# A change to a kernel

A Trainium2 kernel in raw Bass. Each change is traced through the code before it is run; then its result is given, and at the end why.

## The inputs

From the reference program:

~~~python
kernel_name = 'mk_lm_tower_d2_tok_ids768_r4_53eee7'
~~~

The reference program's inputs, by name, type and shape:

~~~text
x: int32 [16, 128]
mask_BS_i1_0: int32 [16, 128]
L0_tok_tok_table: float32 [30522, 192]
L0_tok_seg_table: float32 [2, 192]
L0_tok_pos_table: float32 [128, 192]
L0_tok_gamma: float32 [192]
L0_tok_beta: float32 [192]
L0_attn_w_norm1: float32 [192]
L0_attn_W_in: float32 [384, 192]
L0_attn_W_gate: float32 [384, 192]
L0_attn_W_xproj: float32 [128, 384]
L0_attn_W_dt: float32 [384, 96]
L0_attn_b_dt: float32 [384]
L0_attn_A_log: float32 [384, 16]
L0_attn_D_skip: float32 [384]
L0_attn_W_out: float32 [192, 384]
L0_attn_w_ffn_norm: float32 [192]
L0_attn_W_up: float32 [512, 192]
L0_attn_W_gate_ffn: float32 [512, 192]
L0_attn_W_down: float32 [192, 512]
L0_ffn_W1: float32 [8, 768, 192]
L0_ffn_b1: float32 [8, 768]
L0_ffn_W2: float32 [8, 192, 768]
L0_ffn_b2: float32 [8, 192]
L0_ffn_Wr1: float32 [192, 192]
L0_ffn_br1: float32 [192]
L0_ffn_Wr2: float32 [8, 192]
L0_ffn_br2: float32 [8]
L1_attn_c_attn_w: float32 [192, 576]
L1_attn_c_attn_b: float32 [576]
L1_attn_c_proj_w: float32 [192, 192]
L1_attn_c_proj_b: float32 [192]
L1_ffn_gate_w: float32 [16, 192]
L1_ffn_w1: float32 [16, 512, 192]
L1_ffn_w2: float32 [16, 192, 512]
L1_ffn_w3: float32 [16, 512, 192]
L1_ffn_sw1: float32 [1024, 192]
L1_ffn_sw2: float32 [192, 1024]
L1_ffn_sw3: float32 [1024, 192]
~~~

## The kernel

This version passes the check below. Parts that the changes do not touch are left out, as marked.

~~~python
from contextlib import ExitStack
import concourse.bass as bass
from concourse import mybir
F32 = mybir.dt.float32
I32 = mybir.dt.int32
BF16 = mybir.dt.bfloat16
ACT = mybir.ActivationFunctionType
ALU = mybir.AluOpType
AXX = mybir.AxisListType.X
ds = bass.ds
P = 128
B = 16
D = 192
KH = 96
CT = 4
NCH = B // CT
CN = CT * P
NST = 16
DG = 3
FF0 = 4
E0, E1 = 8, 16
EF0, EF1 = 6, 4
SF = 8
# ... lines 24 to 26 left out
LN_EPS, RMS_EPS = 1e-5, 1e-6
# ... lines 28 to 31 left out
C_ID, C_TRI, C_ONE, C_CAUSAL = 0, 128, 256, 384
# ... lines 33 to 39 left out
V_N1, V_NF, V_BR1, V_BDT, V_DSK, V_BQK, V_ALOG, V_END = 0, 2, 4, 6, 9, 12, 18, 18 + DG * NST
def tower(nc, tok, seg, tok_tab, seg_tab, pos_tab, consts, rows, cols, w_in, w_gate, w_xdt, w_xbc, w_dt, w_out,
          w_up, w_gf, w_down, w_r1, w_r2, w_qk, w_v, w_proj, w_g, w_s1, w_s3, w_s2, e0_in, e0_out, e1_in, e1_out,
          out):
    with ExitStack() as ctx:
        def sb(name, shape, dt=F32):
            return ctx.enter_context(nc.sbuf_tensor(name, shape, dt))
        def sem(name):
            return ctx.enter_context(nc.semaphore(name))
        ps = ctx.enter_context(nc.psum_tensor("ps", [P, 8, 512], F32))
        sorted_rows = [nc.dram_tensor(f"sorted{n}", (nb * P, D), F32, kind="Internal").ap() for n, nb in ((0, NB0), (1, NB1))]
        expert_rows = [nc.dram_tensor(f"expert{n}", (nb * P, D), F32, kind="Internal").ap() for n, nb in ((0, NB0), (1, NB1))]
        h_rows = sb("h_rows", [P, B, D])
        x_rows = sb("x_rows", [P, B, D])
        tok_i = sb("tok_i", [P, B], I32)
        seg_i = sb("seg_i", [P, B], I32)
        cst = sb("cst", [P, C_END])
        row = sb("row", [P, R_END])
# ... lines 58 to 89 stand in the diff
        vh = sb("vh", [P, CT])
# ... lines 91 to 111 stand in the diff
        vr = part(9216, CT * H * (HD + 1)).rearrange("p (t h d) -> p t h d", t=CT, h=H)
        sm = [part(n, H * P).rearrange("p (b a k) -> p b a k", b=4, a=3) for n in (10240, 13824)]
        pT = [part(n, H * P).rearrange("p (h q) -> p h q", h=H) for n in (11776, 15360)]
        rden = part(13312, H)
        smax = part(13328, H)
# ... lines 117 to 125 left out
        sc0 = sc1[:, :, 0:E0]
# ... lines 127 to 130 left out
        ident = cst[:, C_ID:C_ID + P]
        gamma_b = row[:, R_GAM:R_GAM + D].rearrange("p (a d) -> p a d", a=1).broadcast_to((P, CT, D))
        beta_b = row[:, R_BET:R_BET + D].rearrange("p (a d) -> p a d", a=1).broadcast_to((P, CT, D))
        pos_b = pos[:, :].rearrange("p (a d) -> p a d", a=1).broadcast_to((P, CT, D))
        bproj_b = row[:, R_BP:R_BP + D].rearrange("p (a d) -> p a d", a=1).broadcast_to((P, CT, D))
# ... lines 136 to 141 stand in the diff
        s_bb, s_cb, s_bfree, s_cfree = sem("s_bb"), sem("s_cb"), sem("s_bfree"), sem("s_cfree")
        s_decfree, s_cbfree = sem("s_decfree"), sem("s_cbfree")
        s_dec, s_scan, s_cs, s_hc, s_sumd = sem("s_dec"), sem("s_scan"), sem("s_cs"), sem("s_hc"), sem("s_sumd")
        s_y, s_yT, s_op = sem("s_y"), sem("s_yT"), sem("s_op")
        s_hf, s_hfT, s_fT = sem("s_hf"), sem("s_hfT"), sem("s_fT")
        s_gu, s_sl, s_act, s_dn = sem("s_gu"), sem("s_sl"), sem("s_act"), sem("s_dn")
        s_xn, s_xnT, s_rT, s_r1, s_hr, s_sc, s_ch = [sem(n) for n in ("s_xn", "s_xnT", "s_rT", "s_r1", "s_hr", "s_sc", "s_ch")]
        s_mask, s_rank, s_dl, s_ex, s_pos = [[sem(f"{n}{m}") for m in range(2)] for n in ("s_mask", "s_rank", "s_dl", "s_ex", "s_pos")]
        s_scat = [sem(f"s_scat{m}") for m in range(2)]
        s_w1 = [[sem(f"s_w1_{m}{k}") for k in range(2)] for m in range(2)]
        s_w2 = [[sem(f"s_w2_{m}{k}") for k in range(2)] for m in range(2)]
        s_xb = [[sem(f"s_xb_{m}{k}") for k in range(2)] for m in range(2)]
        s_w1f = [[sem(f"s_w1f_{m}{k}") for k in range(2)] for m in range(2)]
        s_w2f = [[sem(f"s_w2f_{m}{k}") for k in range(2)] for m in range(2)]
        s_xbf = [[sem(f"s_xbf_{m}{k}") for k in range(2)] for m in range(2)]
        s_bt, s_bx, s_bh, s_ba, s_by, s_yb, s_bg = [[sem(f"{n}{m}") for m in range(2)] for n in ("s_bt", "s_bx", "s_bh", "s_ba", "s_by", "s_yb", "s_bg")]
        s_ybf = [[sem(f"s_ybf_{m}{k}") for k in range(2)] for m in range(2)]
        s_yo = [[sem(f"s_yo_{m}{k}") for k in range(2)] for m in range(2)]
        s_g = [sem(f"s_g{m}") for m in range(2)]
        t_xn, t_xnT, t_xT, t_qk, t_qkT, t_v, t_vr = [sem(n) for n in ("t_xn", "t_xnT", "t_xT", "t_qk", "t_qkT", "t_v", "t_vr")]
        t_s, t_ms, t_sm, t_p, t_pt, t_pT, t_o, t_or = [sem(n) for n in ("t_s", "t_ms", "t_sm", "t_p", "t_pt", "t_pT", "t_o", "t_or")]
        t_oT, t_oTs, t_pr, t_fn, t_fnT, t_fT = [sem(n) for n in ("t_oT", "t_oTs", "t_pr", "t_fn", "t_fnT", "t_fT")]
        t_rs, t_gu, t_sl, t_act, t_dn, t_ch = [sem(n) for n in ("t_rs", "t_gu", "t_sl", "t_act", "t_dn", "t_ch")]
        s_fin, s_out = sem("s_fin"), sem("s_out")
        ctx.enter_context(nc.allow_non_contiguous_dma("small vectors"))
        block = ctx.enter_context(nc.Block())
        @block.sync
        def _(sp):
# ... lines 170 to 184 stand in the diff
                sp.dma_start(dst, zero.rearrange("p (a c) -> p a c", a=1).broadcast_to((P, nb // 4, 768)))\
                  .then_inc(s_zero, 16)
            def expert_loads(m, nb, t_in, t_out, n_in, n_out):
                sp.wait_ge(s_pos[m], 1)
                sp.wait_ge(s_scat[m], 32 * 16)
                with sp.Fori(0, nb // 2) as i:
                    for k in range(2):
                        sp.wait_ge(s_xbf[m][k], i + 1)
                        sp.nop(nofuse=True)
                        sp.dma_start(xb[k], sorted_rows[m][ds((i * 2 + k) * P, P), :]).then_inc(s_xb[m][k], 16)
                    e = [sp.value_load(eid[0:1, ds(i * 2 + k, 1)], min_val=0, max_val=t_in.shape[0] - 1) for k in range(2)]
                    for k in range(2):
                        sp.wait_ge(s_w1f[m][k], i + 1)
                        sp.nop(nofuse=True)
                        sp.dma_start(ew_in[k][:, 0:n_in], t_in[ds(e[k], 1), :, :].rearrange("a p n -> (a p) n"))\
                          .then_inc(s_w1[m][k], 16)
                    for k in range(2):
                        sp.wait_ge(s_w2f[m][k], i + 1)
# ... lines 203 to 208 stand in the diff
                sp.wait_ge(s_fin, c + 1)
                sp.dma_start(out[c * CT:(c + 1) * CT].rearrange("t p d -> p t d"), h_rows[:, c * CT:(c + 1) * CT, :])\
                  .then_inc(s_out, 16)
            sp.wait_ge(s_out, NCH * 16)
# ... lines 213 to 236 stand in the diff
                for t in range(B):
                    for r in range(2):
                        pool.indirect_dma_start(sorted_rows[m], bass.IndirectOffsetOnAxis(pos_i[:, r, t:t + 1], 0),
                                                x_rows[:, t, :], None).then_inc(s_scat[m], 16)
            def store_blocks(m, nb):
                with pool.Fori(0, nb // 2) as i:
                    for k in range(2):
                        pool.wait_ge(s_yb[m], i * 2 + k + 1)
                        pool.nop(nofuse=True)
                        pool.dma_start(expert_rows[m][ds((i * 2 + k) * P, P), :], yb[k]).then_inc(s_yo[m][k], 16)
# ... lines 247 to 258 left out
            for m, nb in ((0, NB0), (1, NB1)):
                scatter(m)
                store_blocks(m, nb)
# ... lines 262 to 310 stand in the diff
                if m:
                    act.activation(rt(7, B * ne), rt(6, B * ne), ACT.Exp)
                act.drain().then_inc(s_ex[m], 1)
            route_exp(0, E0)
            with act.Fori(0, NB0 // 2) as i:
                for k in range(2):
                    act.wait_ge(s_w2[0][k], i * 16 + 16)
                    act.wait_ge(s_bh[0], i * 2 + k + 1)
                    for f in range(EF0):
                        act.activation(hbT[k][:, f, :], ps[:, 1 + 2 * k + f // 4, (f % 4) * P:(f % 4 + 1) * P], ACT.Relu,
                                       bias=ew_out[k][:, EF0 * D + f:EF0 * D + f + 1])
                    act.drain().then_inc(s_ba[0], 1)
            with act.Fori(0, NCH) as i:
# ... lines 324 to 337 left out
                for f in range(SF):
                    act.wait_ge(t_gu, i * SF + f + 1)
                    act.activation(actT1[:, f, :], ps[:, 2 * (f % 3), :], ACT.Silu).then_inc(t_sl, 1)
# ... lines 341 to 347 left out
        def _(pe):
            def transposes(src, bank):
                for k in range(2):
                    for j in range(CT):
                        last = pe.transpose(ps[0:KH, bank + k, j * P:(j + 1) * P], src[:, j, k * KH:(k + 1) * KH], ident)
                return last
            def accumulate(o, pairs):
                for n, (lhs, rhs) in enumerate(pairs):
                    last = pe.matmul(o, lhs, rhs, start=(n == 0), stop=(n == len(pairs) - 1))
# ... lines 357 to 434 stand in the diff
                pe.matmul(ps[:, 1, 0:B * ne], cst[:, C_ONE:C_ONE + P], rt(2, B * ne), start=True, stop=True).then_inc(s_rank[m], 1)
            def expert_blocks(m, nb, fg, gated):
                for k in range(2):
                    pe.sem_inc(s_xbf[m][k], 1)
                    pe.sem_inc(s_w1f[m][k], 1)
                    pe.sem_inc(s_w2f[m][k], 1)
# ... lines 441 to 447 left out
                def pair(i, more):
                    for k in range(2):
                        pe.wait_ge(s_bx[m], i * 2 + k + 1)
                        pe.wait_ge(s_w1[m][k], i * 16 + 16)
                        for half in range(2 if gated else 1):
                            for f in range(fg):
                                bank = 1 + 2 * k + (half if gated else f // 4)
# ... lines 455 to 524 left out
            def shared_chunk(i):
                pe.wait_ge(t_fn, i + 1)
                transposes(nr, 6).then_inc(t_fnT, 1)
# ... lines 528 to 531 left out
                for f in range(SF):
                    m = slice(f * P, (f + 1) * P)
                    if f >= 3:
                        pe.wait_ge(t_act, i * SF + f - 2)
                    accumulate(ps[:, 2 * (f % 3), :], [(ws1[:, k, m], xT[:, k, :]) for k in range(2)])
                    accumulate(ps[:, 2 * (f % 3) + 1, :], [(ws3[:, k, m], xT[:, k, :]) for k in range(2)]).then_inc(t_gu, 1)
                pe.wait_ge(t_act, i * SF + SF)
# ... lines 539 to 544 stand in the diff
            route_counts(1, E1)
            expert_blocks(1, NB1, EF1, True)
        @block.vector
        def _(ve):
            def rstd(eps, rms):
# ... lines 550 to 568 left out
            def norm(dst, src, eps, rms=False):
                for j in range(CT):
                    ve.bn_stats(st[:, j, :], src[:, j, :])
                ve.drain()
                for j in range(CT):
                    ve.bn_aggr(mv[:, j, :], st[:, j, :])
                ve.drain()
                rstd(eps, rms)
                for j in range(CT):
                    if rms:
                        ve.tensor_scalar(dst[:, j, :], src[:, j, :], yy[:, j:j + 1], None, ALU.mult)
                    else:
                        ve.tensor_scalar(dst[:, j, :], src[:, j, :], mv[:, j, 0:1], yy[:, j:j + 1], ALU.subtract, ALU.mult)
            def rows_of(bank):
                return ps[:, bank:bank + 2, 0:2 * D].rearrange("p b (j d) -> p b j d", j=2)
            def quad(t):
                return t[:, :, :].rearrange("p (b j) d -> p b j d", b=2)
# ... lines 586 to 681 stand in the diff
                def et(n):
                    return rt(n, B * ne).rearrange("p (e t) -> p e t", e=ne)
                def per_tile(ap):
                    return ap.rearrange("p (t a) -> p t a", a=1).broadcast_to((P, B, ne))
# ... lines 686 to 884 left out
def kernel(**inputs):
# ... lines 886 to 928 left out
    named = dict(
        tok=a["x"].T, seg=a["mask_BS_i1_0"].T, tok_tab=a["L0_tok_tok_table"], seg_tab=a["L0_tok_seg_table"],
        pos_tab=a["L0_tok_pos_table"], consts=c, rows=rows, cols=cols,
        w_in=halves(a["L0_attn_W_in"].T), w_gate=halves(a["L0_attn_W_gate"].T),
        w_xdt=groups(wx[:KH].T), w_xbc=groups(np.concatenate([wx[KH:].T] * 3, 1)), w_dt=a["L0_attn_W_dt"].T,
        w_out=groups(a["L0_attn_W_out"].T), w_up=halves(a["L0_attn_W_up"].T), w_gf=halves(a["L0_attn_W_gate_ffn"].T),
        w_down=groups(a["L0_attn_W_down"].T), w_r1=halves(a["L0_ffn_Wr1"].T), w_r2=halves(a["L0_ffn_Wr2"].T),
        w_qk=halves(np.concatenate([strips(wa[:, :D]), strips(wa[:, D:2 * D])], 1)), w_v=halves(wa[:, 2 * D:]),
        w_proj=halves(a["L1_attn_c_proj_w"]), w_g=halves(a["L1_ffn_gate_w"].T),
        w_s1=halves(a["L1_ffn_sw1"].T), w_s3=halves(a["L1_ffn_sw3"].T), w_s2=groups(a["L1_ffn_sw2"].T),
# ... lines 939 to 946 left out
~~~

## The check

Each version is built for the chip and then run in the instruction-level simulator with its race detector on. The run must end, and the outputs must be finite and agree with the reference within bounds. A version can fail by a data race, a semaphore race, a deadlock, NaN or inf, wrong values, a read of memory that it has not written, or a refusal by the build. The simulator fills memory that was never written with NaN and refuses most reads of bytes that still belong to an earlier tile.

## Change 1, to the kernel above

~~~diff
--- before.py
+++ after.py
@@ -58,32 +58,33 @@
         col = sb("col", [P, V_END])
         pos = sb("pos", [P, D])
         sel = sb("sel", [KH, 32], BF16)
-        neg_a = sb("neg_a", [P, DG, NST])
-        diag_d = sb("diag_d", [P, DG, P])
-        win = sb("win", [KH, 2, DG * P])
-        wgate = sb("wgate", [KH, 2, DG * P])
-        wxdt = sb("wxdt", [P, DG, KH])
-        wxbc = sb("wxbc", [P, DG, KH])
-        wdt = sb("wdt", [KH, DG * P])
-        wout = sb("wout", [P, DG, D])
-        wup = sb("wup", [KH, 2, FF0 * P])
-        wgf = sb("wgf", [KH, 2, FF0 * P])
-        wdown = sb("wdown", [P, FF0, D])
-        wr1 = sb("wr1", [KH, 2, D])
+        wreg = sb("wreg", [P, 7936])
+        def carve(shapes):
+            out, at = [], 0
+            for parts, *dims in shapes:
+                n = 1
+                for d in dims:
+                    n *= d
+                ap = wreg[0:parts, at:at + n]
+                out.append(ap.rearrange("p (a b) -> p a b", a=dims[0]) if len(dims) == 2 else ap)
+                at += n
+            return out
+        win, wgate, wxdt, wxbc, wdt, wout, wup, wgf, wdown, wr1, diag_d, neg_a = carve([
+            (KH, 2, DG * P), (KH, 2, DG * P), (P, DG, KH), (P, DG, KH), (KH, DG * P), (P, DG, D), (KH, 2, FF0 * P),
+            (KH, 2, FF0 * P), (P, FF0, D), (KH, 2, D), (P, DG, P), (P, DG, NST)])
+        wqk, wv, wproj, ws1, ws3, ws2 = carve([
+            (KH, 2, 6 * P), (KH, 2, D), (KH, 2, D), (KH, 2, SF * P), (KH, 2, SF * P), (P, SF, D)])
         wr2 = sb("wr2", [KH, 2, E0])
-        wqk = sb("wqk", [KH, 2, 6 * P])
-        wv = sb("wv", [KH, 2, D])
-        wproj = sb("wproj", [KH, 2, D])
         wg = sb("wg", [KH, 2, E1])
-        ws1 = sb("ws1", [KH, 2, SF * P])
-        ws3 = sb("ws3", [KH, 2, SF * P])
-        ws2 = sb("ws2", [P, SF, D])
         ew_in = [sb(f"ew_in{k}", [KH, 2048]) for k in range(2)]
         ew_out = [sb(f"ew_out{k}", [P, EF0 * D + EF0 + D]) for k in range(2)]
         er = sb("er", [P, CT, D])
         mr = sb("mr", [P, CT, D])
         nr = sb("nr", [P, CT, D])
         xT = sb("xT", [KH, 2, CN])
+        erF = sb("erF", [P, CT, D])
+        nrF = sb("nrF", [P, CT, D])
+        xTF = sb("xTF", [KH, 2, CN])
         st = sb("st", [P, CT, 6])
         mv = sb("mv", [P, CT, 2])
         vv = sb("vv", [P, CT])
@@ -91,21 +92,21 @@
         yy = sb("yy", [P, CT])
         tt = sb("tt", [P, CT])
         ti = sb("ti", [P, CT], I32)
-        arena = sb("arena", [P, 12 * 1536])
+        arena = sb("arena", [P, 13 * 1536 + FF0 * CN])
         def part(n, words, parts=P):
             return arena[0:parts, n:n + words]
         def wide(n):
             return part(n * 1536, 1536).rearrange("p (g t) -> p g t", g=DG)
         zT, dtT, uT, tA = wide(0), wide(1), wide(2), wide(3)
-        dec, bxs, hid, hc = [wide(4), wide(5)], [wide(6), wide(7)], [wide(8), wide(9)], [wide(10), wide(11)]
-        tB = wide(8)
-        actT0 = part(8 * 1536, FF0 * CN).rearrange("p (f t) -> p f t", f=FF0)
-        hrT = part(10 * 1536, 2 * CN, KH).rearrange("p (f t) -> p f t", f=2)
+        dec, bxs, hid, hc = [wide(4), wide(5)], wide(6), [wide(7), wide(8)], [wide(9), wide(10)]
+        dtN, yT = wide(11), wide(12)
+        actT0 = part(13 * 1536, FF0 * CN).rearrange("p (f t) -> p f t", f=FF0)
         cs = sb("cs", [P, 2, CN])
-        dti = cs[0:KH, 0, :]
-        bc_r = cs[0:KH, 1, :]
+        dti = xTF[:, 0, :]
+        bc_r = xTF[:, 1, :]
+        bc_b = nrF[0:KH, 0:2, :].rearrange("p j d -> p (j d)").bitcast(BF16)[:, 0:CN]
         bc_p = sb("bc_p", [KH, CN], BF16)
-        bc_b = nr[0:KH, 0:2, :].rearrange("p j d -> p (j d)").bitcast(BF16)[:, 0:CN]
+        bc_n = sb("bc_n", [KH, CN], BF16)
         g1 = part(0, B * D).rearrange("p (t d) -> p t d", t=B)
         g2 = part(B * D, B * D).rearrange("p (t d) -> p t d", t=B)
         qkT = part(6144, 6 * CN).rearrange("p (f t) -> p f t", f=6)
@@ -136,6 +137,7 @@
         s_idx, s_wa, s_wb, s_zero, s_zz = sem("s_idx"), sem("s_wa"), sem("s_wb"), sem("s_zero"), sem("s_zz")
         s_emb = sem("s_emb")
         s_cst, s_neg = sem("s_cst"), sem("s_neg")
+        s_fsum, s_fn, s_femb = sem("s_fsum"), sem("s_fn"), sem("s_femb")
         s_hn, s_hnT, s_xT = sem("s_hn"), sem("s_hnT"), sem("s_xT")
         s_z, s_gate, s_sig, s_zs = sem("s_z"), sem("s_gate"), sem("s_sig"), sem("s_zs")
         s_xd, s_xbc, s_dti, s_bcp, s_dt, s_sp, s_u = [sem(n) for n in ("s_xd", "s_xbc", "s_dti", "s_bcp", "s_dt", "s_sp", "s_u")]
@@ -170,15 +172,13 @@
             sp.dma_start(tok_i[:, :], tok).then_inc(s_idx, 16)
             sp.dma_start(seg_i[:, :], seg).then_inc(s_idx, 16)
             first = [(cst[:, :], consts), (row[:, :], rows.broadcast_to((P, R_END))), (col[:, :], cols), (pos[:, :], pos_tab),
-                     (win[:, :, :], w_in), (wgate[:, :, :], w_gate), (wxdt[:, :, :], w_xdt), (wxbc[:, :, :], w_xbc),
-                     (wdt[:, :], w_dt), (wout[:, :, :], w_out), (wup[:, :, :], w_up), (wgf[:, :, :], w_gf),
-                     (wdown[:, :, :], w_down), (wr1[:, :, :], w_r1), (wr2[:, :, :], w_r2)]
-            later = [(wqk[:, :, :], w_qk), (wv[:, :, :], w_v), (wproj[:, :, :], w_proj), (wg[:, :, :], w_g),
-                     (ws1[:, :, :], w_s1), (ws3[:, :, :], w_s3), (ws2[:, :, :], w_s2)]
+                     (win, w_in), (wgate, w_gate), (wxdt, w_xdt), (wxbc, w_xbc),
+                     (wdt, w_dt), (wout, w_out), (wup, w_up), (wgf, w_gf),
+                     (wdown, w_down), (wr1, w_r1), (wr2[:, :, :], w_r2), (wg[:, :, :], w_g)]
+            later = [(wqk, w_qk), (wv, w_v), (wproj, w_proj),
+                     (ws1, w_s1), (ws3, w_s3), (ws2, w_s2)]
             for dst, src in first:
                 sp.dma_start(dst, src).then_inc(s_wa, 16)
-            for dst, src in later:
-                sp.dma_start(dst, src).then_inc(s_wb, 16)
             sp.wait_ge(s_zz, 1)
             for m, nb in ((0, NB0), (1, NB1)):
                 dst = sorted_rows[m].rearrange("(p n c) d -> p n (c d)", p=P, c=4)
@@ -203,6 +203,9 @@
                         sp.nop(nofuse=True)
                         sp.dma_start(ew_out[k][:, 0:n_out], t_out[ds(e[k], 1), :, :].rearrange("a p n -> (a p) n"))\
                           .then_inc(s_w2[m][k], 16)
+            sp.wait_ge(s_ch, NCH)
+            for dst, src in later:
+                sp.dma_start(dst, src).then_inc(s_wb, 16)
             expert_loads(0, NB0, e0_in, e0_out, 2 * EF0 * P, EF0 * D + EF0 + D)
             expert_loads(1, NB1, e1_in, e1_out, 4 * EF1 * P, EF1 * D)
             for c in range(NCH):
@@ -213,24 +216,48 @@
         @block.gpsimd
         def _(pool):
             pool.wait_ge(s_idx, 32)
-            for c in range(NCH):
+            def embed(c):
                 for t in range(c * CT, (c + 1) * CT):
                     pool.indirect_dma_start(h_rows[:, t, :], None, tok_tab, bass.IndirectOffsetOnAxis(tok_i[:, t:t + 1], 0))\
                         .then_inc(s_emb, 16)
                     pool.indirect_dma_start(x_rows[:, t, :], None, seg_tab, bass.IndirectOffsetOnAxis(seg_i[:, t:t + 1], 0))\
                         .then_inc(s_emb, 16)
                 pool.wait_ge(s_emb, (c + 1) * 2 * CT * 16)
+            def enter_sum(c):
+                pool.tensor_tensor(erF[:, :, :], h_rows[:, ds(c * CT, CT), :], x_rows[:, ds(c * CT, CT), :], ALU.add)
+                pool.drain()
+                pool.tensor_tensor(erF[:, :, :], erF[:, :, :], pos_b, ALU.add)
+                pool.drain().then_inc(s_fsum, 1)
+            def enter_affine(c):
+                pool.wait_ge(s_fn, c + 1)
+                pool.tensor_tensor(erF[:, :, :], erF[:, :, :], gamma_b, ALU.mult)
+                pool.drain()
+                pool.tensor_tensor(erF[:, :, :], erF[:, :, :], beta_b, ALU.add)
+                pool.drain().then_inc(s_femb, 1)
+            def scan_chunk(i, last):
+                for s in range(NST):
+                    k, n = s % 2, i * NST + s
+                    pool.wait_ge(s_scan, n + 1)
+                    pool.wait_ge(s_cs, n + 1)
+                    pool.wait_ge(s_sumd, n + 1)
+                    pool.tensor_tensor(hc[k], hid[k], cs[:, k:k + 1, :].broadcast_to((P, DG, CN)), ALU.mult)\
+                        .then_inc(s_hc, 1)
+                    pool.drain().then_inc(s_cfree, 1)
+                    if not last and s == 0:
+                        enter_sum(i + 1)
+                    if not last and s == 4:
+                        enter_affine(i + 1)
+            embed(0)
+            pool.wait_ge(s_wa, 16 * 16)
+            enter_sum(0)
+            embed(1)
+            enter_affine(0)
+            for c in range(2, NCH):
+                embed(c)
             pool.sem_inc(s_cfree, 2)
-            with pool.Fori(0, NCH) as i:
-                with pool.Fori(0, NST // 2) as q:
-                    for k in range(2):
-                        n = i * NST + q * 2 + k
-                        pool.wait_ge(s_scan, n + 1)
-                        pool.wait_ge(s_cs, n + 1)
-                        pool.wait_ge(s_sumd, n + 1)
-                        pool.tensor_tensor(hc[k], hid[k], cs[:, k:k + 1, :].broadcast_to((P, DG, CN)), ALU.mult)\
-                            .then_inc(s_hc, 1)
-                        pool.drain().then_inc(s_cfree, 1)
+            with pool.Fori(0, NCH - 1) as i:
+                scan_chunk(i, False)
+            scan_chunk(NCH - 1, True)
             def scatter(m):
                 pool.wait_ge(s_zero, 32)
                 pool.wait_ge(s_pos[m], 1)
@@ -262,49 +289,73 @@
                 gather(m, nb)
         @block.scalar
         def _(act):
-            act.wait_ge(s_wa, 15 * 16)
-            act.activation(neg_a[:, :, :], col[:, V_ALOG:V_END].rearrange("p (g s) -> p g s", g=DG), ACT.Exp).then_inc(s_neg, 1)
-            act.sem_inc(s_cbfree, 2)
-            with act.Fori(0, NCH) as i:
+            act.wait_ge(s_wa, 16 * 16)
+            act.activation(neg_a, col[:, V_ALOG:V_END].rearrange("p (g s) -> p g s", g=DG), ACT.Exp).then_inc(s_neg, 1)
+            def enter_gates(c, gs):
+                for g in gs:
+                    act.wait_ge(s_gate, c * DG + g + 1)
+                    act.activation(tA[:, g, :], ps[:, (5, 7, 6)[g], :], ACT.Sigmoid).then_inc(s_sig, 1)
+            def enter_low(c):
+                act.wait_ge(s_xd, c + 1)
+                act.activation(dti, ps[0:KH, 5, :], ACT.Copy).then_inc(s_dti, 1)
+            def enter_softplus(c):
                 for g in range(DG):
-                    act.wait_ge(s_gate, i * DG + g + 1)
-                    act.activation(tA[:, g, :], ps[:, 5 + g, :], ACT.Sigmoid).then_inc(s_sig, 1)
-                act.wait_ge(s_xd, i + 1)
-                act.activation(dti, ps[0:KH, 0, :], ACT.Copy).then_inc(s_dti, 1)
-                for g in range(DG):
-                    act.wait_ge(s_dt, i * DG + g + 1)
+                    act.wait_ge(s_dt, c * DG + g + 1)
                     bdt = col[:, V_BDT + g:V_BDT + g + 1]
                     act.activation(tA[:, g, :], ps[:, 5 + g, :], ACT.Abs, bias=bdt)
-                    act.activation(dtT[:, g, :], ps[:, 5 + g, :], ACT.Relu, bias=bdt)
+                    act.activation(dtN[:, g, :], ps[:, 5 + g, :], ACT.Relu, bias=bdt)
                 act.drain()
-                act.activation(tB, tA, ACT.Exp, scale=-1.0)
+                act.activation(tA, tA, ACT.Exp, scale=-1.0)
                 act.drain()
-                act.activation(tA, tB, ACT.Ln, bias=1.0)
+                act.activation(tA, tA, ACT.Ln, bias=1.0)
                 act.drain().then_inc(s_sp, 1)
+            def leave_silu(c, fs):
+                for f in fs:
+                    act.wait_ge(s_gu, c * FF0 + f + 1)
+                    act.activation(actT0[:, f, :], ps[:, (5, 7, 6, 5)[f], :], ACT.Silu).then_inc(s_sl, 1)
+            def leave_router(c):
+                act.wait_ge(s_r1, c + 1)
+                for k in range(2):
+                    act.activation(xT[:, k, :], ps[0:KH, 5 + k, :], ACT.Relu, bias=col[0:KH, V_BR1 + k:V_BR1 + k + 1])
+                act.drain().then_inc(s_hr, 1)
+            def scan_chunk(i, first, last):
                 act.wait_ge(s_u, i + 1)
-                with act.Fori(0, NST // 2) as q:
-                    for k in range(2):
-                        n = i * NST + q * 2 + k
-                        act.wait_ge(s_decfree, n + 1)
-                        for g in range(DG):
-                            o = dec[k][:, g, :].rearrange("p (b t) -> p b t", b=CT)
-                            s = dtT[:, g, :].rearrange("p (b t) -> p b t", b=CT)
-                            act.activation(o[:, :, 1:P], s[:, :, 1:P], ACT.Exp,
-                                           scale=neg_a[:, g, ds(q * 2 + k, 1)])
-                        act.drain().then_inc(s_dec, 1)
-                        act.wait_ge(s_cb, n + 1)
-                        act.wait_ge(s_cfree, n + 1)
-                        act.activation(cs[:, k, :], ps[:, 5 + k, :], ACT.Copy).then_inc(s_cs, 1)
-                        act.drain().then_inc(s_cbfree, 1)
+                for s in range(NST):
+                    k, n = s % 2, i * NST + s
+                    act.wait_ge(s_decfree, n + 1)
+                    for g in range(DG):
+                        o = dec[k][:, g, :].rearrange("p (b t) -> p b t", b=CT)
+                        t = dtT[:, g, :].rearrange("p (b t) -> p b t", b=CT)
+                        act.activation(o[:, :, 1:P], t[:, :, 1:P], ACT.Exp, scale=neg_a[:, g, s:s + 1])
+                    act.drain().then_inc(s_dec, 1)
+                    act.wait_ge(s_cb, n + 1)
+                    act.wait_ge(s_cfree, n + 1)
+                    act.activation(cs[:, k, :], ps[:, 1, :], ACT.Copy).then_inc(s_cs, 1)
+                    act.drain().then_inc(s_cbfree, 1)
+                    if not first:
+                        if s in (4, 5):
+                            leave_silu(i - 1, ((0, 1), (2, 3))[s - 4])
+                        if s == 9:
+                            leave_router(i - 1)
+                    if not last:
+                        if s == 11:
+                            enter_gates(i + 1, (0, 1, 2))
+                        if s == 13:
+                            enter_low(i + 1)
+                        if s == 15:
+                            enter_softplus(i + 1)
                 act.wait_ge(s_y, i + 1)
-                act.activation(uT, ps[:, 2:5, :], ACT.Copy).then_inc(s_yT, 1)
-                for f in range(FF0):
-                    act.wait_ge(s_gu, i * FF0 + f + 1)
-                    act.activation(actT0[:, f, :], ps[:, 4 + f, :], ACT.Silu).then_inc(s_sl, 1)
-                act.wait_ge(s_r1, i + 1)
-                for k in range(2):
-                    act.activation(hrT[:, k, :], ps[0:KH, k, :], ACT.Relu, bias=col[0:KH, V_BR1 + k:V_BR1 + k + 1])
-                act.drain().then_inc(s_hr, 1)
+                act.activation(yT, ps[:, 2:5, :], ACT.Copy).then_inc(s_yT, 1)
+            act.sem_inc(s_cbfree, 1)
+            enter_gates(0, (0, 1, 2))
+            enter_low(0)
+            enter_softplus(0)
+            scan_chunk(0, True, False)
+            with act.Fori(1, NCH - 1) as i:
+                scan_chunk(i, False, False)
+            scan_chunk(NCH - 1, False, True)
+            leave_silu(NCH - 1, range(FF0))
+            leave_router(NCH - 1)
             def route_exp(m, ne):
                 act.wait_ge(s_dl[m], 1)
                 act.activation(rt(5, B), rt(4, B), ACT.Exp)
@@ -357,78 +408,139 @@
                 return last
             def row_slot(bank, j):
                 return ps[:, bank + j // 2, (j % 2) * D:(j % 2 + 1) * D]
-            pe.wait_ge(s_wa, 15 * 16)
+            pe.wait_ge(s_wa, 16 * 16)
             pe.wait_ge(s_cst, 1)
-            pe.sem_inc(s_sumd, 2)
-            with pe.Fori(0, NCH) as i:
-                pe.wait_ge(s_hn, i + 1)
-                transposes(nr, 0).then_inc(s_hnT, 1)
-                pe.wait_ge(s_xT, i + 1)
-                for g in range(DG):
-                    m = slice(g * P, (g + 1) * P)
-                    accumulate(ps[:, 5 + g, :], [(wgate[:, k, m], xT[:, k, :]) for k in range(2)]).then_inc(s_gate, 1)
-                for g in range(DG):
-                    m = slice(g * P, (g + 1) * P)
-                    last = accumulate(ps[:, 2 + g, :], [(win[:, k, m], xT[:, k, :]) for k in range(2)])
-                last.then_inc(s_z, 1)
-                pe.wait_ge(s_zs, i + 1)
-                accumulate(ps[0:KH, 0, :], [(wxdt[:, g, :], zT[:, g, :]) for g in range(DG)]).then_inc(s_xd, 1)
-                accumulate(ps[0:KH, 1, :], [(wxbc[:, g, :], zT[:, g, :]) for g in range(DG)]).then_inc(s_xbc, 1)
-                pe.wait_ge(s_dti, i + 1)
+            def enter_turn(c):
+                pe.wait_ge(s_hn, c + 1)
+                transposes(nrF, 5).then_inc(s_hnT, 1)
+            def enter_in(c, g):
+                m = slice(g * P, (g + 1) * P)
+                if g == 0:
+                    pe.wait_ge(s_xT, c + 1)
+                if g == 2:
+                    pe.wait_ge(s_zs, c * DG + 1)
+                accumulate(ps[:, (5, 7, 6)[g], :], [(wgate[:, k, m], xTF[:, k, :]) for k in range(2)]).then_inc(s_gate, 1)
+                if g:
+                    pe.wait_ge(s_sig, c * DG + g)
+                accumulate(ps[:, (6, 5, 7)[g], :], [(win[:, k, m], xTF[:, k, :]) for k in range(2)]).then_inc(s_z, 1)
+            def enter_low(c):
+                pe.wait_ge(s_zs, c * DG + DG)
+                accumulate(ps[0:KH, 5, :], [(wxdt[:, g, :], zT[:, g, :]) for g in range(DG)]).then_inc(s_xd, 1)
+                accumulate(ps[0:KH, 6, :], [(wxbc[:, g, :], zT[:, g, :]) for g in range(DG)]).then_inc(s_xbc, 1)
+            def enter_steps(c):
+                pe.wait_ge(s_dti, c + 1)
+                pe.wait_ge(s_bcp, c + 1)
                 for g in range(DG):
                     pe.matmul(ps[:, 5 + g, :], wdt[:, g * P:(g + 1) * P], dti, start=True, stop=True).then_inc(s_dt, 1)
-                def spread(q, k):
-                    n = i * NST + q * 2 + k
+            def leave_out(c):
+                pe.wait_ge(s_yT, c + 1)
+                for j in range(CT):
+                    last = accumulate(row_slot(5, j), [(yT[:, g, j * P:(j + 1) * P], wout[:, g, :]) for g in range(DG)])
+                last.then_inc(s_op, 1)
+            def leave_turn(c):
+                pe.wait_ge(s_hf, c + 1)
+                transposes(nr, 5).then_inc(s_hfT, 1)
+            def leave_mlp(c, f):
+                m = slice(f * P, (f + 1) * P)
+                if f == 0:
+                    pe.wait_ge(s_fT, c + 1)
+                if f >= 2:
+                    pe.wait_ge(s_act, c * FF0 + f - 1)
+                accumulate(ps[:, (5, 7, 6, 5)[f], :], [(wgf[:, k, m], xT[:, k, :]) for k in range(2)])
+                if f:
+                    pe.wait_ge(s_sl, c * FF0 + f)
+                accumulate(ps[:, (6, 5, 7, 6)[f], :], [(wup[:, k, m], xT[:, k, :]) for k in range(2)]).then_inc(s_gu, 1)
+            def leave_down(c):
+                pe.wait_ge(s_act, c * FF0 + FF0)
+                for j in range(CT):
+                    o = ps[:, (7, 5)[j // 2], (j % 2) * D:(j % 2 + 1) * D]
+                    last = accumulate(o, [(actT0[:, f, j * P:(j + 1) * P], wdown[:, f, :]) for f in range(FF0)])
+                last.then_inc(s_dn, 1)
+            def leave_turn_again(c):
+                pe.wait_ge(s_xn, c + 1)
+                transposes(nr, 6).then_inc(s_xnT, 1)
+            def leave_router(c):
+                pe.wait_ge(s_rT, c + 1)
+                for f in range(2):
+                    last = accumulate(ps[0:KH, 5 + f, :], [(wr1[:, k, f * KH:(f + 1) * KH], xT[:, k, :]) for k in range(2)])
+                last.then_inc(s_r1, 1)
+            def leave_scores(c):
+                pe.wait_ge(s_hr, c + 1)
+                for j in range(CT):
+                    last = accumulate(ps[:, 7, j * E0:(j + 1) * E0], [(xT[:, k, j * P:(j + 1) * P], wr2[:, k, :]) for k in range(2)])
+                last.then_inc(s_sc, 1)
+            def scan_chunk(i, first, last):
+                def spread(s):
+                    n = i * NST + s
                     pe.wait_ge(s_bfree, n + 1)
                     pe.nop(nofuse=True)
-                    pe.matmul(ps[:, k, :], sel[:, ds(q * 2 + k, 1)].broadcast_to((KH, P)), bc_p[:, :],
-                              start=True, stop=True).then_inc(s_bb, 1)
+                    pe.matmul(ps[:, 0, :], sel[:, s:s + 1].broadcast_to((KH, P)), bc_p[:, :], start=True, stop=True).then_inc(s_bb, 1)
                     pe.wait_ge(s_cbfree, n + 1)
                     pe.nop(nofuse=True)
-                    pe.matmul(ps[:, 5 + k, :], sel[:, ds(q * 2 + k + NST, 1)].broadcast_to((KH, P)), bc_p[:, :],
+                    pe.matmul(ps[:, 1, :], sel[:, NST + s:NST + s + 1].broadcast_to((KH, P)), bc_p[:, :],
                               start=True, stop=True).then_inc(s_cb, 1)
-                def add_state(q, k, stop=False):
-                    pe.wait_ge(s_hc, i * NST + q * 2 + k + 1)
-                    for g in range(DG):
-                        last = pe.matmul(ps[:, 2 + g, :], ident, hc[k][:, g, :], start=False, stop=stop)
-                    last.then_inc(s_sumd, 1)
                 pe.wait_ge(s_u, i + 1)
+                if not first:
+                    pe.wait_ge(s_yT, i)
+                spread(0)
                 for g in range(DG):
                     pe.matmul(ps[:, 2 + g, :], diag_d[:, g, :], zT[:, g, :], start=True, stop=False)
-                spread(0, 0)
-                spread(0, 1)
-                with pe.Fori(0, NST // 2 - 1) as q:
-                    for k in range(2):
-                        spread(q + 1, k)
-                        add_state(q, k)
-                add_state(NST // 2 - 1, 0)
-                add_state(NST // 2 - 1, 1, stop=True)
+                for s in range(NST):
+                    if s + 1 < NST:
+                        spread(s + 1)
+                    if not first:
+                        if s == 0:
+                            leave_out(i - 1)
+                        if s == 3:
+                            leave_turn(i - 1)
+                        if s in (4, 5):
+                            leave_mlp(i - 1, 2 * s - 8)
+                            leave_mlp(i - 1, 2 * s - 7)
+                        if s == 6:
+                            leave_down(i - 1)
+                        if s == 8:
+                            leave_turn_again(i - 1)
+                        if s == 9:
+                            leave_router(i - 1)
+                        if s == 10:
+                            leave_scores(i - 1)
+                    if not last:
+                        if s == 10:
+                            enter_turn(i + 1)
+                        if s == 11:
+                            if not first:
+                                pe.wait_ge(s_ch, i)
+                            enter_in(i + 1, 0)
+                            enter_in(i + 1, 1)
+                        if s == 12:
+                            enter_in(i + 1, 2)
+                        if s == 13:
+                            enter_low(i + 1)
+                        if s == 15:
+                            enter_steps(i + 1)
+                    pe.wait_ge(s_hc, i * NST + s + 1)
+                    for g in range(DG):
+                        add = pe.matmul(ps[:, 2 + g, :], ident, hc[s % 2][:, g, :], start=False, stop=(s == NST - 1))
+                    add.then_inc(s_sumd, 1)
                 pe.drain().then_inc(s_y, 1)
-                pe.wait_ge(s_yT, i + 1)
-                for j in range(CT):
-                    last = accumulate(row_slot(0, j), [(uT[:, g, j * P:(j + 1) * P], wout[:, g, :]) for g in range(DG)])
-                last.then_inc(s_op, 1)
-                pe.wait_ge(s_hf, i + 1)
-                transposes(nr, 2).then_inc(s_hfT, 1)
-                pe.wait_ge(s_fT, i + 1)
-                for f in range(FF0):
-                    m = slice(f * P, (f + 1) * P)
-                    accumulate(ps[:, 4 + f, :], [(wgf[:, k, m], xT[:, k, :]) for k in range(2)])
-                    accumulate(ps[:, f, :], [(wup[:, k, m], xT[:, k, :]) for k in range(2)]).then_inc(s_gu, 1)
-                pe.wait_ge(s_act, i * FF0 + FF0)
-                for j in range(CT):
-                    last = accumulate(row_slot(4, j), [(actT0[:, f, j * P:(j + 1) * P], wdown[:, f, :]) for f in range(FF0)])
-                last.then_inc(s_dn, 1)
-                pe.wait_ge(s_xn, i + 1)
-                transposes(nr, 6).then_inc(s_xnT, 1)
-                pe.wait_ge(s_rT, i + 1)
-                for f in range(2):
-                    last = accumulate(ps[0:KH, f, :], [(wr1[:, k, f * KH:(f + 1) * KH], xT[:, k, :]) for k in range(2)])
-                last.then_inc(s_r1, 1)
-                pe.wait_ge(s_hr, i + 1)
-                for j in range(CT):
-                    last = accumulate(ps[:, 2, j * E0:(j + 1) * E0], [(hrT[:, k, j * P:(j + 1) * P], wr2[:, k, :]) for k in range(2)])
-                last.then_inc(s_sc, 1)
+            pe.sem_inc(s_sumd, 2)
+            enter_turn(0)
+            for g in range(DG):
+                enter_in(0, g)
+            enter_low(0)
+            enter_steps(0)
+            scan_chunk(0, True, False)
+            with pe.Fori(1, NCH - 1) as i:
+                scan_chunk(i, False, False)
+            scan_chunk(NCH - 1, False, True)
+            leave_out(NCH - 1)
+            leave_turn(NCH - 1)
+            for f in range(FF0):
+                leave_mlp(NCH - 1, f)
+            leave_down(NCH - 1)
+            leave_turn_again(NCH - 1)
+            leave_router(NCH - 1)
+            leave_scores(NCH - 1)
             def route_counts(m, ne):
                 pe.wait_ge(s_mask[m], 1)
                 pe.matmul(ps[:, 0, 0:B * ne], cst[:, C_TRI:C_TRI + P], rt(2, B * ne), start=True, stop=True)
@@ -539,6 +651,7 @@
                 for j in range(CT):
                     last = accumulate(row_slot(6, j), [(actT1[:, f, j * P:(j + 1) * P], ws2[:, f, :]) for f in range(SF)])
                 last.then_inc(t_dn, 1)
+            pe.wait_ge(s_wb, 6 * 16)
             with pe.Fori(0, NCH) as i:
                 attention_chunk(i)
                 shared_chunk(i)
@@ -586,96 +699,151 @@
             ve.memset(zero, 0.0).then_inc(s_zz, 1)
             for k in range(2):
                 ve.memset(dec[k].rearrange("p g (b t) -> p (g b) t", b=CT)[:, :, 0:1], 0.0)
-            ve.wait_ge(s_wa, 15 * 16)
+            ve.wait_ge(s_wa, 16 * 16)
             ve.tensor_copy(sel[:, :], cst[0:KH, C_SEL:C_SEL + 32])
             for g in range(DG):
                 ve.tensor_scalar(diag_d[:, g, :], ident, col[:, V_DSK + g:V_DSK + g + 1], None, ALU.mult)
             ve.wait_ge(s_neg, 1)
-            ve.tensor_scalar(neg_a[:, :, :], neg_a[:, :, :], -1.0, None, ALU.mult)
+            ve.tensor_scalar(neg_a, neg_a, -1.0, None, ALU.mult)
             ve.drain().then_inc(s_cst, 1)
             ve.wait_ge(s_zero, 32)
-            ve.sem_inc(s_bfree, 2)
+            ve.sem_inc(s_bfree, 1)
             ve.sem_inc(s_decfree, 2)
-            with ve.Fori(0, NCH) as i:
-                chunk = ds(i * CT, CT)
-                ve.wait_ge(s_emb, i * (2 * CT * 16) + 2 * CT * 16)
-                ve.tensor_tensor(er[:, :, :], h_rows[:, chunk, :], x_rows[:, chunk, :], ALU.add)
-                ve.drain()
-                ve.tensor_tensor(er[:, :, :], er[:, :, :], pos_b, ALU.add)
-                ve.drain()
-                norm(er, er, LN_EPS)
-                ve.drain()
-                ve.tensor_tensor(er[:, :, :], er[:, :, :], gamma_b, ALU.mult)
-                ve.drain()
-                ve.tensor_tensor(er[:, :, :], er[:, :, :], beta_b, ALU.add)
-                ve.drain()
-                norm(mr, er, LN_EPS)
-                ve.drain()
-                norm(nr, mr, RMS_EPS, rms=True)
+            def enter_norm(c):
+                ve.wait_ge(s_fsum, c + 1)
+                norm(erF, erF, LN_EPS)
+                ve.drain().then_inc(s_fn, 1)
+            def enter_rows(c):
+                ve.wait_ge(s_femb, c + 1)
+                ve.tensor_copy(h_rows[:, ds(c * CT, CT), :], erF[:, :, :])
+                norm(nrF, erF, LN_EPS)
+                ve.drain()
+                ve.tensor_copy(x_rows[:, ds(c * CT, CT), :], nrF[:, :, :])
+            def enter_rms(c):
+                ve.drain()
+                norm(nrF, nrF, RMS_EPS, rms=True)
                 ve.drain().then_inc(s_hn, 1)
-                ve.wait_ge(s_hnT, i + 1)
+            def enter_xT(c):
+                ve.wait_ge(s_hnT, c + 1)
                 for k in range(2):
-                    ve.tensor_scalar(xT[:, k, :], ps[0:KH, k, :], col[0:KH, V_N1 + k:V_N1 + k + 1], None, ALU.mult)
+                    ve.tensor_scalar(xTF[:, k, :], ps[0:KH, 5 + k, :], col[0:KH, V_N1 + k:V_N1 + k + 1], None, ALU.mult)
                 ve.drain().then_inc(s_xT, 1)
-                ve.wait_ge(s_z, i + 1)
-                ve.wait_ge(s_sig, i * DG + DG)
-                ve.tensor_tensor(zT, ps[:, 2:5, :], tA, ALU.mult)
-                ve.drain().then_inc(s_zs, 1)
-                ve.wait_ge(s_xbc, i + 1)
-                ve.wait_ge(s_dti, i + 1)
-                ve.tensor_copy(bc_p[:, :], ps[0:KH, 1, :])
-                ve.drain()
-                ve.tensor_tensor(bc_r, ps[0:KH, 1, :], bc_p[:, :], ALU.subtract)
-                ve.drain()
+            def enter_z(c):
+                for g in range(DG):
+                    ve.wait_ge(s_z, c * DG + g + 1)
+                    ve.wait_ge(s_sig, c * DG + g + 1)
+                    ve.tensor_tensor(zT[:, g, :], ps[:, (6, 5, 7)[g], :], tA[:, g, :], ALU.mult).then_inc(s_zs, 1)
+            def enter_bc(c):
+                ve.wait_ge(s_xbc, c + 1)
+                ve.wait_ge(s_dti, c + 1)
+                ve.tensor_copy(bc_n[:, :], ps[0:KH, 6, :])
+                ve.drain()
+                ve.tensor_tensor(bc_r, ps[0:KH, 6, :], bc_n[:, :], ALU.subtract)
+                ve.drain().then_inc(s_bcp, 1)
                 ve.tensor_copy(bc_b, bc_r)
-                ve.tensor_copy(bc_p[32:64, :], bc_r[32:64, :])
+                ve.tensor_copy(bc_n[32:64, :], bc_r[32:64, :])
                 ve.drain()
                 ve.tensor_tensor(bc_r, bc_r, bc_b, ALU.subtract)
                 ve.drain()
-                ve.tensor_copy(bc_p[64:96, :], bc_r[64:96, :])
-                ve.wait_ge(s_sp, i + 1)
-                ve.tensor_tensor(dtT, dtT, tA, ALU.add)
+                ve.tensor_copy(bc_n[64:96, :], bc_r[64:96, :])
+                ve.drain()
+            def hand_over(c):
+                ve.wait_ge(s_sp, c + 1)
+                ve.tensor_copy(bc_p[:, :], bc_n[:, :])
+                ve.tensor_tensor(dtT, dtN, tA, ALU.add)
                 ve.drain()
                 ve.tensor_tensor(uT, dtT, zT, ALU.mult)
                 ve.drain().then_inc(s_u, 1)
-                with ve.Fori(0, NST // 2) as q:
-                    for k in range(2):
-                        n = i * NST + q * 2 + k
-                        ve.wait_ge(s_bb, n + 1)
-                        ve.tensor_tensor(bxs[k], uT, ps[:, k:k + 1, :].broadcast_to((P, DG, CN)), ALU.mult)
-                        ve.drain().then_inc(s_bfree, 1)
-                        ve.wait_ge(s_dec, n + 1)
-                        ve.wait_ge(s_cfree, n + 1)
-                        ve.tensor_tensor_scan(hid[k].rearrange("p g t -> p (g t)"), dec[k].rearrange("p g t -> p (g t)"),
-                                              bxs[k].rearrange("p g t -> p (g t)"), 0.0, ALU.mult, ALU.add).then_inc(s_scan, 1)
-                        ve.drain().then_inc(s_decfree, 1)
-                ve.wait_ge(s_op, i + 1)
-                ve.tensor_tensor(quad(mr), quad(mr), rows_of(0), ALU.add)
-                ve.drain()
-                ve.tensor_tensor(er[:, :, :], er[:, :, :], mr[:, :, :], ALU.add)
+            def leave_rows(c):
+                ve.wait_ge(s_op, c + 1)
+                chunk = ds(c * CT, CT)
+                ve.tensor_tensor(quad(mr), x_rows[:, chunk, :].rearrange("p (b j) d -> p b j d", b=2), rows_of(5), ALU.add)
+                ve.drain()
+                ve.tensor_tensor(er[:, :, :], h_rows[:, chunk, :], mr[:, :, :], ALU.add)
                 norm(nr, mr, RMS_EPS, rms=True)
                 ve.drain().then_inc(s_hf, 1)
-                ve.wait_ge(s_hfT, i + 1)
+            def leave_xT(c):
+                ve.wait_ge(s_hfT, c + 1)
                 for k in range(2):
-                    ve.tensor_scalar(xT[:, k, :], ps[0:KH, 2 + k, :], col[0:KH, V_NF + k:V_NF + k + 1], None, ALU.mult)
+                    ve.tensor_scalar(xT[:, k, :], ps[0:KH, 5 + k, :], col[0:KH, V_NF + k:V_NF + k + 1], None, ALU.mult)
                 ve.drain().then_inc(s_fT, 1)
-                for f in range(FF0):
-                    ve.wait_ge(s_sl, i * FF0 + f + 1)
-                    ve.tensor_tensor(actT0[:, f, :], actT0[:, f, :], ps[:, f, :], ALU.mult).then_inc(s_act, 1)
-                ve.wait_ge(s_dn, i + 1)
-                ve.tensor_tensor(quad(er), quad(er), rows_of(4), ALU.add)
-                ve.drain()
-                ve.tensor_copy(h_rows[:, chunk, :], er[:, :, :])
+            def leave_act(c, fs):
+                for f in fs:
+                    ve.wait_ge(s_sl, c * FF0 + f + 1)
+                    ve.tensor_tensor(actT0[:, f, :], actT0[:, f, :], ps[:, (6, 5, 7, 6)[f], :], ALU.mult).then_inc(s_act, 1)
+            def leave_norm(c):
+                ve.wait_ge(s_dn, c + 1)
+                for b, bank in ((0, 7), (1, 5)):
+                    ve.tensor_tensor(er[:, 2 * b:2 * b + 2, :], er[:, 2 * b:2 * b + 2, :],
+                                     ps[:, bank, 0:2 * D].rearrange("p (j d) -> p j d", j=2), ALU.add)
+                ve.drain()
+                ve.tensor_copy(h_rows[:, ds(c * CT, CT), :], er[:, :, :])
                 norm(nr, er, LN_EPS)
                 ve.drain().then_inc(s_xn, 1)
-                ve.tensor_copy(x_rows[:, chunk, :], nr[:, :, :])
-                ve.wait_ge(s_xnT, i + 1)
+                ve.tensor_copy(x_rows[:, ds(c * CT, CT), :], nr[:, :, :])
+            def leave_rT(c):
+                ve.wait_ge(s_xnT, c + 1)
                 ve.tensor_copy(xT[:, :, :], ps[0:KH, 6:8, :])
                 ve.drain().then_inc(s_rT, 1)
-                ve.wait_ge(s_sc, i + 1)
-                ve.tensor_tensor(sc0[:, chunk, :], ps[:, 2, 0:CT * E0].rearrange("p (j e) -> p j e", e=E0),
+            def leave_scores(c):
+                ve.wait_ge(s_sc, c + 1)
+                ve.tensor_tensor(sc0[:, ds(c * CT, CT), :], ps[:, 7, 0:CT * E0].rearrange("p (j e) -> p j e", e=E0),
                                  row[:, R_BR2:R_BR2 + E0].rearrange("p (a e) -> p a e", a=1).broadcast_to((P, CT, E0)), ALU.add)
                 ve.drain().then_inc(s_ch, 1)
+            def scan_chunk(i, first, last):
+                hand_over(i)
+                for s in range(NST):
+                    k, n = s % 2, i * NST + s
+                    ve.wait_ge(s_bb, n + 1)
+                    ve.tensor_tensor(bxs, uT, ps[:, 0:1, :].broadcast_to((P, DG, CN)), ALU.mult)
+                    ve.drain().then_inc(s_bfree, 1)
+                    ve.wait_ge(s_dec, n + 1)
+                    ve.wait_ge(s_cfree, n + 1)
+                    ve.tensor_tensor_scan(hid[k].rearrange("p g t -> p (g t)"), dec[k].rearrange("p g t -> p (g t)"),
+                                          bxs.rearrange("p g t -> p (g t)"), 0.0, ALU.mult, ALU.add).then_inc(s_scan, 1)
+                    ve.drain().then_inc(s_decfree, 1)
+                    if not first:
+                        if s == 1:
+                            leave_rows(i - 1)
+                        if s == 3:
+                            leave_xT(i - 1)
+                        if s in (4, 5):
+                            leave_act(i - 1, ((0, 1), (2, 3))[s - 4])
+                        if s == 6:
+                            leave_norm(i - 1)
+                        if s == 8:
+                            leave_rT(i - 1)
+                        if s == 10:
+                            leave_scores(i - 1)
+                    if not last:
+                        if s == 2:
+                            enter_norm(i + 1)
+                        if s == 7:
+                            enter_rows(i + 1)
+                        if s == 9:
+                            enter_rms(i + 1)
+                        if s == 10:
+                            enter_xT(i + 1)
+                        if s == 12:
+                            enter_z(i + 1)
+                        if s == 14:
+                            enter_bc(i + 1)
+            enter_norm(0)
+            enter_rows(0)
+            enter_rms(0)
+            enter_xT(0)
+            enter_z(0)
+            enter_bc(0)
+            scan_chunk(0, True, False)
+            with ve.Fori(1, NCH - 1) as i:
+                scan_chunk(i, False, False)
+            scan_chunk(NCH - 1, False, True)
+            leave_rows(NCH - 1)
+            leave_xT(NCH - 1)
+            leave_act(NCH - 1, range(FF0))
+            leave_norm(NCH - 1)
+            leave_rT(NCH - 1)
+            leave_scores(NCH - 1)
             def route(m, ne, nb, sc):
                 def te(n):
                     return rt(n, B * ne).rearrange("p (t e) -> p t e", t=B)
~~~

### Trace

1. The diff, hunk by hunk.
- Buffers: one `wreg` [P, 7936] holds two overlaid weight sets. `erF`, `nrF`, `xTF` and `bc_n` are new.
- Arena: it is relaid with single `bxs`, and with `dtN`, `yT` and `actT0` at the end. `dti`/`bc_r` move to `xTF` and `bc_b` to `nrF`.
- Semaphores: `s_fsum`, `s_fn`, `s_femb` are new.
- sync: `first` has 16 loads. `later` has 6 and is issued after `s_ch >= NCH`.
- gpsimd: it gains `embed`, `enter_sum` and `enter_affine`, and its scan loop is unrolled to 16 steps.
- scalar: it runs enter/leave pieces inside scan steps. `s_cbfree` is seeded with 1.
- tensor: B is spread into bank 0 and C into bank 1, y sits in banks 2-4, work in 5-7. Pieces are placed at fixed steps.
- tensor, later: `s_wb` is awaited at 6*16 before the attention loop.
- vector: the same split, with `s_bfree` seeded with 1 and `s_zs`/`s_z` counted per g.

2. Space and overlay. The first set is 768+768+288+288+384+576+1024+1024+768+384+384+48 = 6704 words. The second is 1536+384+384+2048+2048+1536 = 7936 words, so both fit. The overlay saves 6704 words. Arena growth is 1536+2048 = 3584 words, and `erF`, `nrF`, `xTF`, `bc_n` add 768+768+1024+256 = 2816, in all 6400. The net is a reduction.

3. Is the first set still read when `later` overwrites it? The fourth `s_ch` increment follows `s_sc`, which follows the `wr1` matmuls in tensor order and `s_hr`. The `neg_a` and `diag_d` reads are older. `sp.wait_ge(s_ch, NCH)` therefore covers the overwrite. `first` counts to 16, matching every `16 * 16`.
Any older wait on `s_wb` is in lines left out and stays undecided.

4. Embedding. `enter_sum(0)` follows the `s_emb` wait for 128 and `s_wa` for `pos`. `enter_norm` waits on `s_fsum`, `enter_affine` on `s_fn` and `enter_rows` on `s_femb`. Rewriting `erF` at pool step 0 follows `s_scan`, which the vector engine raises after `enter_rows` of the previous chunk. These orders are closed by semaphores.

5. Single-buffered B and C. `spread(s)` waits for `s_bfree >= n+1` and `s_cbfree >= n+1`. With a seed of 1, matrix n may be written only after n reads. So `spread(s)` for C needs scalar copies 0..n-1 to be finished. This matters because the tensor queue issues `spread(s + 1)` at the head of step s, before that step's pieces. At step s it therefore requires the scalar engine to have finished the C copy of step s itself.

6. Buffers of the scan. `bxs` is written and scanned by one engine with drains between. `hid[k]` is rewritten for n only with `s_cfree >= n+1`, which is 2 + (n-1), so product n-2 is done. `hc[k]` at n needs `s_sumd >= n+1`, meaning sums to n-2 are done. `cs[k]` follows the same count. None of these collides.

7. Leave pieces, middle chunk, banks 5-7.
- Step 0 `leave_out` uses 5 and 6. Step 1 `leave_rows` reads them and raises `s_hf`. Step 3 `transposes(nr, 5)` follows.
- Step 4: f=0 uses 5 and 6. For f=1 the gate uses 7, and up uses 5 after `s_sl` count 1.
- Step 4's head `spread(5)` needs C copy 4, which scalar makes before `leave_silu`. Scalar at step 4 asks for `s_gu` 1 and 2, both raised by tensor step 4. That pairing works.
- Step 5 asks for f=2 and f=3 on both sides and works the same way.
- Step 9: scalar waits on `s_r1`, and tensor raises it at step 9 after `spread(10)`, which needs copy 9, already made.

8. Enter pieces at steps 11 and 12. Scalar runs `if s == 11: enter_gates(i + 1, (0, 1, 2))`, all three sigmoids. Tensor runs `enter_in(i + 1, 0)` and `enter_in(i + 1, 1)` at step 11, but `enter_in(i + 1, 2)` only at `if s == 12`. Does a tensor wait stand before that third piece which the blocked scalar engine must meet?

9. Numbers in chunk 0 (i = 0), which is the first `scan_chunk`. The prologue `enter_gates(0, ...)` used `s_gate` 1..3.
- Tensor step 11: `spread(12)` needs `s_cbfree >= 13`. Copies 0..11 plus the seed give 13, so it passes. The two enters raise `s_gate` to 4, then 5. The wait `s_sig >= 4` inside g=1 is met by scalar's first sigmoid.
- Scalar step 11: copy 11 is done before the gates, then `s_gate >= 4` and `>= 5` pass. The third is `act.wait_ge(s_gate, c * DG + g + 1)` with c=1, g=2, so it wants 6.
- Tensor step 11 ends with the sum, which needs `s_hc >= 12`. Pool needs scan 11 and copy 11, both done, so tensor enters step 12.
- Tensor step 12 opens with `spread(13)`. Its B half needs `s_bfree >= 14`, which vector step 12 can supply once `s_bb` 13 exists. Its C half needs `s_cbfree >= 14`.
- `s_cbfree` is 1 + 12 = 13. The fourteenth unit is the drain after copy 12, in scalar step 12, which sits behind the wait for `s_gate` 6.
- `s_gate` 6 comes from `enter_in(1, 2)`, which in tensor order sits behind `spread(13)`.

10. Can another increment break the cycle? `s_cbfree` is raised only by `act.sem_inc(s_cbfree, 1)` and the scalar drain, and `s_gate` only inside `enter_in`. Scalar's queue is strict FIFO in the Trainium skill's PSUM page, and the waits are in program order. The tensor engine's reordering pulls only weight loads ahead, per the skill's TensorE page, so it cannot move the third gate matmul before the wait. No schedule avoids the cycle.

11. Are the vector and pool engines in a position to help? Vector step 12 waits for `s_dec` 13, produced in scalar step 12, so it stops too. Pool step 12 stops on `s_scan` 13. All engines come to rest, and sync stands at `s_ch >= 4`.

12. Remaining places. `enter_low(1)` at step 13 on both sides would match, as would `enter_softplus` and `enter_steps` at 15. `enter_bc` at vector step 14 feeds `s_bcp` before tensor step 15. Bank 7 for the g=1 gate is guarded by `pe.wait_ge(s_ch, i)` in later chunks and by `s_u` in chunk 0. `dti` in `xTF` is written only after `s_xd`, past the gate matmuls' reads. No race is met ahead of step 12 of chunk 0.

13. Ranking. The cycle between `s_gate` 6 and `s_cbfree` 14 is certain on every schedule and arises in the first chunk. The unseen `s_wb` wait could matter only later. The forecast is a deadlock: tensor waits in `spread(13)` while scalar waits for the third gate at step 11.

Verdict before the run: it deadlocks (chance of passing: 3 in 100).

### Result

The version deadlocked.

~~~text
DeadlockException: Deadlock detected!
simulate(): machine quiescent with 10 timeline(s) still parked — deadlock:
  Core 0: PE waits for ACT, ACT waits for PE.
  The program has branches, so an instruction said to be still to come may never run.
  Core 0: PE is stuck at I-2047 (EventSemaphore, just before kernel.py:480): s_cbfree (Sem130) is 13 and must be >= 14. ACT I-1233 (Drain, just before kernel.py:329) would add 1, but comes 8 instructions after I-1224, where ACT is stuck; 35 more instructions would add to it.
  Core 0: ACT is stuck at I-1224 (Activation, kernel.py:297): s_gate (Sem115) is 5 and must be >= 6. PE I-2051 (Matmult, kernel.py:407) would add 1, but comes 3 instructions after I-2047, where PE is stuck; 3 more instructions would add to it.
  Core 0: DVE is stuck at I-3790 (EventSemaphore, just before kernel.py:802): s_dec (Sem131) is 12 and must be >= 13. ACT I-1229 (Drain, just before kernel.py:333) would add 1, but comes 5 instructions after I-1224, where ACT is stuck; 35 more instructions would add to it.
  Core 0: SP is stuck at I-74 (DMACopy, kernel.py:208): s_ch (Sem152) is 0 and must be >= 4. DVE I-4224 (Drain, just before kernel.py:729)
~~~

## Trying a fix

Steps 8 and 9 found it: ACT wants `s_gate` 6 at step 11, PE wants `s_cbfree` 14 in `spread(13)`. ACT's third sigmoid must follow its copy 12, so it moves to step 12; moving PE's third gate earlier would instead stall on `s_zs`.

~~~diff
--- before.py
+++ after.py
@@ -340,5 +340,7 @@
                     if not last:
                         if s == 11:
-                            enter_gates(i + 1, (0, 1, 2))
+                            enter_gates(i + 1, (0, 1))
+                        if s == 12:
+                            enter_gates(i + 1, (2,))
                         if s == 13:
                             enter_low(i + 1)
~~~

Copy 12 now supplies `s_cbfree` 14 and decay 12 supplies `s_dec` 13 before ACT waits for `s_gate` 6. Vector step 12 then raises `s_zs` 4, which PE's third piece needs. Counts, order per engine and space stay unchanged. The other printed pairings, steps 0 to 10 and 13 to 15, were recounted and close. What remains is a fault hidden behind this one, perhaps in left-out lines such as other `s_wb` waits. Chance of passing: 80 in 100.

The patched version passed the check.

The run confirms that gate 2 after copy 12 breaks the cycle, and that neither the left-out lines nor any `s_wb` wait in them blocks the rest; the patched version was not run on a chip. The patch cures the fault and adds no semaphore. The text before the run says that the order per engine stays unchanged, but ACT's order does change: its third sigmoid now comes after its decays and copy of step 12. That gives up nothing, since PE issues the third gate only behind `spread(13)`, which needs that copy.

## Why change 1 failed

The rule: a wait in one engine's step must not need what the producer issues behind a wait that only the first engine's later instructions can meet. It comes from the code's wait counts and per-engine order; by the Trainium skill's pages named in step 10, a chip would hang too (not run). Before the change, PE issued all three gates of a chunk before its first `spread`, so no C copy stood between them.

The trace in hindsight. Step 9 decided it, on the arithmetic of step 5, and both hold; step 11's vector stop at `s_dec` 13 and sync stop at `s_ch >= 4` are confirmed as well. Step 3 left open any older wait on `s_wb` in unprinted lines; the stop in chunk 0 comes before that could matter, and the patched version, which changes only the gate placement, shows in the simulator that it blocks nothing. The trace named no second fault, and the run showed none.

To carry over. When one chunk's work is interleaved into another's scan steps, check on each pair of engines that a wait placed in step s needs nothing that the producer issues behind a wait which only the waiter's later instructions can meet, directly or through a third engine. Work that the producer issues in step s+1 is safe to wait for when no such wait stands before it. Count in the single-buffer handshakes, such as `s_cbfree` seeded with 1, that tie the producer's next step to the waiter's next step.
